# A change to a kernel

A Trainium2 kernel in Tile. Each change is traced through the code before it is run; then its result is given, and at the end why.

## The inputs

From the reference program:

~~~python
kernel_name = 'mk_cond_resid_d1_seqx_r2_c37050'
_drawn_inputs = setup_inputs
def setup_inputs(seed: int=0):
    np.random.seed(seed)
    _w = jnp.asarray
    def _rec_inputs():
        import jax
        import jax.numpy as jnp
        _rk = jax.random.key(seed)
        x = 7.22e-05 + 1 * jax.random.normal(jax.random.fold_in(_rk, 1), (8, 512, 1024), jnp.float32)
        _lenS = 512 - jax.random.randint(jax.random.fold_in(_rk, 7), (8,), 0, max(1, 512 // 4) + 1, jnp.int32)
        _lenS2 = 512 - jax.random.randint(jax.random.fold_in(_rk, 8), (8,), 0, max(1, 512 // 4) + 1, jnp.int32)
        cond_2048 = jax.random.bernoulli(jax.random.fold_in(_rk, 11), 0.5063, (8, 1024)).astype(jnp.float32)
        return (x, cond_2048)
    x, cond_2048 = _rec_inputs()
    def _L0_cond_setup():
        import jax, jax.numpy as jnp
        import numpy as np
        NH = 8
        NEG = -1e+30
        key = jax.random.key(seed)
        k1, k2, k3, k4 = jax.random.split(key, 4)
        B, D, T = (4, 512, 1024)
        x = jax.random.normal(k1, (B, D, T), dtype=jnp.float32)
        mask = jax.random.randint(k2, (B, T), 0, 2).astype(jnp.float32)
        lim = float(np.sqrt(6.0 / (D + D)))
        Wq = jax.random.uniform(k3, (D, D), dtype=jnp.float32, minval=-lim, maxval=lim)
        Wo = jax.random.uniform(k4, (D, D), dtype=jnp.float32, minval=-lim, maxval=lim)
        return {'x': x, 'mask': mask, 'Wq': Wq, 'Wo': Wo}
    _L0_cond_all = _L0_cond_setup()
    _L0_cond_in = {k: v for k, v in _L0_cond_all.items() if k in ('Wq', 'Wo')}
    del _L0_cond_all
    return {'x': x, 'cond_2048': cond_2048, 'L0_cond_Wq': _L0_cond_in['Wq'], 'L0_cond_Wo': _L0_cond_in['Wo']}
def setup_inputs(seed=0):
    import zlib
    import numpy as np
    out = dict(_drawn_inputs(seed))
    spreads = {}
    factors = {}
    for name, (base, spread) in spreads.items():
        noise = np.random.default_rng([zlib.crc32(name.encode()), seed]).standard_normal(out[name].shape)
        drawn = base * np.exp(spread * noise) if base else spread * noise
        out[name] = jnp.asarray(drawn.astype(out[name].dtype))
    for name, factor in factors.items():
        out[name] = (out[name] * factor).astype(out[name].dtype)
    return out
~~~

## The kernel

This version passes the check below. Parts that the changes do not touch are left out, as marked.

~~~python
import math
from collections import defaultdict, deque
from contextlib import ExitStack
import concourse.bass as bass
import concourse.tile as tile
from concourse import mybir
from concourse.masks import make_identity
from concourse._compat import with_exitstack
F32 = mybir.dt.float32
I32 = mybir.dt.int32
AF = mybir.ActivationFunctionType
ALU = mybir.AluOpType
AX = mybir.AxisListType
PSUM = bass.MemoryType.PSUM
DRAM = bass.MemoryType.DRAM
NH = 8
NEG = -1e30
BIG = 3.0e38
Q = 32
SHORT = 536
LONG = 576
TINY = 1e-26
@with_exitstack
def attention_of_all_tokens(ctx, tc, x, mask, out, ident, wqT, woT):
    nc = tc.nc
    B, D, T = x.shape
    P = 128
    DK = D // NH
    SCALE = 1.0 / math.sqrt(DK)
    ND = D // P
    NT = T // P
    NB = 512
    NN = T // NB
    G = NB // P
    A = P // Q
    sb = ctx.enter_context(tc.tile_pool(name="gsb", bufs=2))
    ps = ctx.enter_context(tc.tile_pool(name="gps", bufs=2, space=PSUM))
    dr = ctx.enter_context(tc.tile_pool(name="gdr", bufs=2, space=DRAM))
    def bank(name):
        return ps.tile([P, NB], F32, tag="t", name=name, bufs=4)
    xs, cqs, ncs, npens = {}, {}, {}, {}
    def load_batch(b):
        xs[b] = []
        for c in range(ND):
            xt = sb.tile([P, T], F32, tag="x", name=f"x_{b}_{c}", bufs=ND)
            nc.sync.dma_start(xt, x[b, c * P : (c + 1) * P, :])
            xs[b].append(xt)
    def load_mask(b):
        cq = sb.tile([P, NT], F32, tag="cq", name=f"cq_{b}")
        with nc.allow_non_contiguous_dma(reason="a column of the mask"):
            nc.sync.dma_start(cq, mask[b].rearrange("(t p) -> p t", p=P))
        n = sb.tile([P, NB], F32, tag="nc", name=f"nc_{b}")
# ... lines 53 to 58 left out
        npen = sb.tile([P, T], F32, tag="npen", name=f"npen_{b}")
# ... lines 60 to 63 left out
    def prep_tasks(b, pr):
        nm = f"{b}_{pr}"
        qT = sb.tile([P, T], F32, tag="qT", name=f"qT_{nm}", bufs=1)
        def project(n):
# ... lines 68 to 80 left out
            for h in range(2):
                rows = slice(h * DK, (h + 1) * DK)
                q2 = sb.tile([P, T], F32, tag="q2", name=f"q2_{nm}_{h}", bufs=3)
# ... lines 84 to 86 left out
                k2 = sb.tile([P, NB], F32, tag="k2", name=f"k2_{nm}_{h}", bufs=3)
                nc.gpsimd.tensor_tensor(k2, q2[:, 0:NB], ncs[b], ALU.mult)
                q2s[b, pr, h], k2s[b, pr, h] = q2, k2
        def values():
            v = sb.tile([P, T], F32, tag="v", name=f"v_{nm}", bufs=1)
            nc.vector.transpose(
                v.rearrange("p (j b) -> p b j", j=Q), qT.rearrange("p (b j) -> p b j", j=Q)
            )
            vds[b, pr] = dr.tile([P, T], F32, tag="vd", name=f"vd_{nm}", bufs=3)
            nc.sync.dma_start(vds[b, pr], v)
        return [lambda n=n: project(n) for n in range(NN)] + [values]
    vds = {}
    def spread(b, pr, h):
        if (b, pr) not in vds:
            return
        v4 = sb.tile([P, DK, T // Q], F32, tag="v4", name=f"v4_{b}_{pr}_{h}", bufs=2)
        for a in range(A):
            nc.sync.dma_start(
                v4[a * Q : (a + 1) * Q, :, :].rearrange("i (d j) b -> i d (j b)", d=2),
                vds[b, pr][h * DK : (h + 1) * DK, :].rearrange("(d i) n -> i d n", i=Q),
            )
        v4s[b, pr, h] = v4
    es, rs, sums, ris, tes, rbs, cTs, avs = {}, {}, {}, {}, {}, {}, {}, {}
    def scores(u):
# ... lines 111 to 113 left out
        s = ps.tile([P, T], F32, tag="s", name=f"s_{nm}")
# ... lines 115 to 123 left out
        if c == 0:
            sums[b, pr, h] = sb.tile([P, NT], F32, tag="sum", name=f"sum_{nm}")
            rs[b, pr, h] = sb.tile([P, T // Q, NT, Q], F32, tag="r", name=f"r_{nm}")
        e = sb.tile([P, T], F32, tag="e", name=f"e_{nm}", bufs=3)
        least = sb.tile([P, 1], F32, tag="least", name=f"least_{nm}", bufs=4)
# ... lines 129 to 135 left out
    def turn(u):
        b, pr, h, c = u
        nc.vector.transpose(
            rs[b, pr, h][:, :, c, :], es.pop(u).rearrange("p (b j) -> p b j", j=Q)
        )
    def invert(head):
        ris[head] = sb.tile([P, NT], F32, tag="ri", name="ri_%d_%d_%d" % head)
        nc.vector.reciprocal(ris[head], sums.pop(head))
    def shares(head):
# ... lines 145 to 149 left out
        rt = sb.tile([NT, P], F32, tag="rt", name=f"rt_{nm}")
        nc.scalar.copy(rt, pt[:NT, :P])
        row = dr.tile([NT, P], F32, tag="row", name=f"row_{nm}")
        nc.sync.dma_start(row, rt)
        if h == 0:
            rbs[b, pr] = sb.tile([P, T], F32, tag="rb", name=f"rb_{nm}", bufs=1)
# ... lines 156 to 159 left out
    def attend(head, part):
# ... lines 161 to 180 left out
        if h == 0:
            tes[b, pr] = [
                sb.tile([P, NT, A, Q], F32, tag=f"te{m}", name=f"te{m}_{nm}", bufs=1)
                for m in range(2)
            ]
            cTs[b, pr] = [
                sb.tile([P, NB], F32, tag="cT", name=f"cT_{nm}_{n}", bufs=10) for n in range(NN)
# ... lines 188 to 207 left out
    def output(b, ec, n):
        nm = f"{b}_{ec}_{n}"
        cols = slice(n * NB, (n + 1) * NB)
        xr = sb.tile([P, NB], F32, tag="xr", name=f"xr_{nm}")
# ... lines 212 to 221 left out
        o = sb.tile([P, NB], F32, tag="o", name=f"o_{nm}")
# ... lines 223 to 270 left out
def attention_of_kept_tokens(ctx, tc, x, mask, wq, wo, out, ident, wqT, woT, verdict, flag, NK):
    nc = tc.nc
    B, D, T = x.shape
    P = 128
    DK = D // NH
    SCALE = 1.0 / math.sqrt(DK)
    ND = D // P
    NT = T // P
    NB = 512
    NN = T // NB
    A = P // Q
    K = D // Q
    NQ = 4
    TA = T // A
    NC = -(-LONG // P)
    LAST = NC - 1
    LP = LAST * P
    W = NC * P
    QW = LP + DK
    E = NB // 2
    KK = K // 2
    XW = QW // 2
    HD = D // 2
    RUN = P - P // NT
    assert LP < NK <= LONG == QW and DK == P // 2 and TA == NT * Q and KK * DK == D
    KH, END = NK // 2, NK - LP
    SH = Q if END <= Q else DK
    SW = SH * ND
# ... lines 299 to 301 left out
    sb = ctx.enter_context(tc.tile_pool(name="fsb", bufs=2))
    ps = ctx.enter_context(tc.tile_pool(name="fps", bufs=2, space=PSUM))
    dr = ctx.enter_context(tc.tile_pool(name="fdr", bufs=2, space=DRAM))
    keep = ctx.enter_context(tc.tile_pool(name="keep", bufs=1))
    meaning = keep.tile([P, P], F32, name="meaning")
    key = keep.tile([P, NC], F32, name="key")
    place = keep.tile([P, NC], F32, name="place")
    starts = keep.tile([P, NC], F32, name="starts")
    crossT = keep.tile([P, ND, D], F32, name="crossT")
    kept = keep.tile([P, B], F32, name="kept")
    last_begin = keep.tile([1, NT], I32, name="last_begin")
    means_of = dr.tile([D], F32, name="means_of", bufs=1)
    spots_of = dr.tile([T], F32, name="spots_of", bufs=1)
    block_origin = keep.tile([P, B, NT], I32, name="block_origin")
    pads = keep.tile([P, B, NC], F32, name="pads")
    pens = keep.tile([P, B, NC], F32, name="pens")
    blanks = keep.tile([P, B, NC], F32, name="blanks")
    low = keep.tile([P, 2, LAST], F32, name="low")
    lowest = keep.tile([P, DK], F32, name="lowest")
    sums = [keep.tile([P, 2, NC], F32, name=f"sums_{i}") for i in range(2)]
    ris = [keep.tile([P, Q], F32, name=f"ris_{i}") for i in range(2)]
    homes = [keep.tile([B * NT, P], F32, name=f"home_{i}") for i in range(2)]
    seen = {}
    ranks = dr.tile([B * NT, P], F32, name="ranks", bufs=1)
    places_of = dr.tile([B, T], F32, name="places_of", bufs=1)
    rows_of_x = [dr.tile([T + 1, D], F32, name=f"xd_{b}", bufs=1) for b in range(B)]
    def banks(name, tag="t"):
        return ps.tile([P, 2, NB], F32, tag=tag, name=name, bufs=2 if tag == "s" else 1)
    def flip(to, block, r):
        nc.tensor.matmul(to, block, ident[heads[r], heads[r]], start=True, stop=True)
    behind = mybir.DependencyInfo(mybir.DependencyClass.Sync, mybir.DependencyReason.DATA)
    reads = {}
    def follow(mm, read):
        if read:
            tc.add_manual_dep(mm.ins, read, behind, reason="other row tiles' banks")
# ... lines 337 to 339 left out
    def by_quarters(t):
        return t.rearrange("(k f) (a t) -> a f k t", k=K, a=A)
    def parted(t):
        return t.rearrange("p (h k f) -> p k h f", h=2, f=Q)
    def whole_features(t):
        return t.rearrange("p (k h f) -> p k h f", h=2, f=Q)
    def plain(b):
        return b in (0, B - 1)
    def in_blocks(t, b):
        return t.rearrange(
            "p k (t i) -> p i k t" if plain(b) else "p k (i t) -> p i k t", i=NT
        )
    def by_tokens(t):
        return t.rearrange("(p i) c -> p i c", i=NT)
    def piece(i):
        half, a = divmod(i // 2, A // 2)
        return a + (i % 2) * A // 2, slice(half * K // 2, (half + 1) * K // 2)
    def load_piece(b, i, queue=None):
        a, ks = piece(i)
        if i == 0:
            xs[b] = sb.tile([P, K, TA], F32, tag="x", name=f"x_{b}", bufs=2)
        (queue or (nc.sync, nc.scalar)[i % 2]).dma_start(
            xs[b][a * Q : (a + 1) * Q, ks, :], by_quarters(x[b])[a][:, ks, :]
        )
    def load_natural(b, r, to):
        features = x[b].rearrange("(d p) t -> d p t", d=ND)
        for d in range(ND):
            nc.sync.dma_start(to[:, d, :], features[d][:, r * NB : (r + 1) * NB])
    def turn_first(c, pt, x0):
        for d in range(ND):
            nc.tensor.transpose(
                pt[:, 0, d * P : (d + 1) * P], x0[:, d, c * P : (c + 1) * P], ident
            )
        tag = "oc" if c < 3 else "xin"
        xt = xts[c] = sb.tile([P, D], F32, tag=tag, name=f"xt_0_{c}", bufs=3 if c < 3 else NC)
        nc.scalar.copy(xt, pt[:, 0, :])
    def pack_first(c, pt, at):
        xc = place_columns(0)
# ... lines 378 to 388 left out
    def keep_rows(c):
        rows = sb.tile([P, D], F32, tag="g", name=f"xr_0_{c}", bufs=NT)
        nc.gpsimd.tensor_copy(parted(rows), whole_features(xts.pop(c)))
        nc.gpsimd.dma_start(rows_of_x[0][c * P : (c + 1) * P, :], rows)
    def turn(b, i):
        n = NT // NQ
        xt = sb.tile([P, n, D], F32, tag="xt", name=f"xt_{b}_{i}", bufs=2)
        blocks = in_blocks(xs[b], b)[:, i * n : (i + 1) * n]
        nc.vector.transpose(
            xt.rearrange("p i (h k f) -> p i k h f", h=2, f=Q),
            blocks.rearrange("p i (k h) t -> p i k h t", h=2),
        )
        def store():
            nc.sync.dma_start(by_tokens(rows_of_x[b][:T, :])[:, i * n : (i + 1) * n, :], xt)
        stores[1].append(store)
    def end_rows(b):
        nc.gpsimd.dma_start(rows_of_x[b][T : T + 1, :], seen["zero"])
    def add_features(b, i):
        if i == 0:
            xbars[b] = sb.tile([P, K], F32, tag="xbar", name=f"xbar_{b}")
        ks = slice(i * K // NQ, (i + 1) * K // NQ)
        nc.vector.tensor_reduce(xbars[b][:, ks], xs[b][:, ks, :], axis=AX.X, op=ALU.add)
    def place_ranks(b):
        rank = sb.tile([P, T], F32, tag="rank", name=f"rank_{b}", bufs=1)
        found = sb.tile([P, NC], F32, tag="found", name=f"found_{b}")
        source = sb.tile([P, 2 * NC], I32, tag="source", name=f"source_{b}")
        searches[b] = rank, found, source
    def load_ranks(b, queue=None):
        place_ranks(b)
        (queue or nc.sync).dma_start(
            searches[b][0],
            ranks[b * NT : (b + 1) * NT, :].rearrange("c p -> (c p)").partition_broadcast(P),
        )
    def search(b, i):
        rank, found, source = searches[b]
        junk = sb.tile([P, T], F32, tag="junk", name=f"junk_{b}_{i}", bufs=1)
        col = slice(i, i + 1)
        at = i * DK
        nc.vector.tensor_scalar(
            junk[:, : T - at], rank[:, at:], place[:, col], 0.0, ALU.is_le, ALU.add, accum_out=found[:, col]
        )
    def place_halves(b):
        rank, found, source = searches[b]
        nc.vector.tensor_tensor(found, found, starts, ALU.add)
        nc.vector.tensor_scalar(found, found, 2.0, None, ALU.mult)
        evens, odds = source[:, 0 : 2 * NC : 2], source[:, 1 : 2 * NC - 1 : 2]
        quads = [slice(q * Q, (q + 1) * Q) for q in range(A)]
        for r in range(2):
            low, high = quads[2 * r], quads[2 * r + 1]
            nc.vector.tensor_copy(evens[low], found[low])
            nc.vector.tensor_scalar(evens[high], found[low], 1.0, None, ALU.add)
            nc.vector.tensor_copy(odds[low], found[high, :LAST])
            nc.vector.tensor_scalar(odds[high], found[high, :LAST], 1.0, None, ALU.add)
    def gather(b, i):
        xin = xins[b, i] = sb.tile([P, D], F32, tag="xin", name=f"xin_{b}_{i}", bufs=NC)
# ... lines 444 to 448 left out
        for to, of, at in rows:
# ... lines 450 to 455 left out
    def turn_columns(b, i):
        j = 2 if i < LAST else 1
        xin, xc = xins.pop((b, i))[:, : j * HD], place_columns(b)
        nc.vector.transpose(
            xc[:, :, i * DK : i * DK + j * Q].rearrange("p k (j t) -> p j k t", j=j),
            xin.rearrange("p (j k f) -> p j k f", j=j, f=Q),
        )
    def place_columns(b):
        if b not in xcs:
            if b:
                xcs[b] = sb.tile([P, KK, XW + 1], F32, tag="xc", name=f"xc_{b}", bufs=2)
            else:
                xcs[b] = sb.tile([P, ND, NK + P], F32, tag="xc", name=f"xc_{b}", bufs=2)
        return xcs[b]
    def put_mean(b, pt):
        xc = place_columns(b)
        at = 384
        nc.tensor.matmul(pt[:, 1, at : at + K], meaning, xbars[b], start=True, stop=True)
        def end():
            means = pt[:, 1, at : at + K].rearrange("p (k h) -> p h k", h=2)
            for h in range(2):
                rows = slice(DK + h * Q, DK + (h + 1) * Q)
                nc.vector.tensor_copy(xc[rows, :, KH], means[rows, h, :])
        return end
    qTs, qms, vs, tops, biases, shares, pqs = {}, {}, {}, {}, {}, {}, {}
    def place_queries(pair):
        nm = "%d_%d" % pair
        qTs[pair] = sb.tile([P, QW + 1], F32, tag="qT", name=f"qT_{nm}", bufs=2)
        return qTs[pair]
    def fill_queries(pair, pq):
        nc.scalar.copy(qTs[pair][:, NK : QW + 1], pq[:, 1, KH - (QW - NK) : KH + 1])
    def keep_mean(pair):
        qms[pair] = sb.tile([P, 1], F32, tag="qm", name="qm_%d_%d" % pair, bufs=4)
        nc.vector.tensor_copy(qms[pair], qTs[pair][:, QW : QW + 1])
        if pair[0] == B - 1:
            lasts[pair[1]] = qms[pair]
# ... lines 492 to 546 left out
    def turn_values(pair, pt):
        qT = qTs[pair]
        v = vs[pair] = sb.tile([P, NC, P], F32, tag="v", name="v_%d_%d" % pair, bufs=2)
# ... lines 550 to 556 left out
        def end():
            copy = nc.vector.tensor_copy(
                v[:, :LAST, :].rearrange("p c (h d) -> p h c d", h=2),
                pt[:, :, :E].rearrange("p h (c d) -> p h c d", c=LAST),
            )
            reads["turned"] = copy.ins.name
        return end
    def turn_last_values(pair, pt):
        qT, v = qTs[pair], vs[pair]
        for h in range(2):
            for c in range(2):
                flip(pt[heads[c], h, :DK], qT[heads[h], LP:QW], h)
        def end():
            copy = nc.vector.tensor_copy(
                v[:, LAST, :].rearrange("p (h d) -> p h d", h=2), pt[:, :, :DK]
            )
            reads["values"] = copy.ins.name
        return end
    lasts = {}
    squares = {}
    def square(pair):
        sq = squares[pair] = sb.tile([P, NC, P], F32, tag="sq", name="sq_%d_%d" % pair, bufs=1)
        nc.scalar.activation(sq[:, :LAST, :], vs[pair][:, :LAST, :], AF.Square)
    def top_of(pair):
# ... lines 581 to 583 left out
        lengths = sb.tile([P, 2 * NC], F32, tag="len", name=f"len_{nm}")
# ... lines 585 to 590 left out
        tops[pair] = sb.tile([P, 1], F32, tag="top", name=f"top_{nm}")
        nc.vector.tensor_reduce(tops[pair], lengths, axis=AX.X, op=ALU.max)
    def bias_of(pair, pt):
# ... lines 594 to 600 left out
        m = sb.tile([P, 1], F32, tag="m", name=f"m_{nm}")
# ... lines 602 to 604 left out
        biases[pair] = sb.tile([P, NC], F32, tag="bias", name=f"bias_{nm}")
        nc.vector.tensor_scalar(biases[pair], pens[:, b, :], m, None, ALU.add)
    def blank_share(pair):
        b, pr = pair
        nm = f"{b}_{pr}"
        share = sb.tile([P, NC], F32, tag="share", name=f"share_{nm}")
        nc.scalar.activation(share, biases[pair], AF.Exp)
        nc.vector.tensor_tensor(share, share, blanks[:, b, :], ALU.mult)
        nc.vector.tensor_tensor(share, pads[:, b, :], share, ALU.subtract)
        shares[pair] = share
    es, rbs, cTs, avs, begun = {}, {}, {}, {}, set()
    def scores(pair, c):
        qT, nm = qTs[pair], "%d_%d_%d" % (*pair, c)
        acc = sums[pair[1] % 2]
        if c < LAST:
            e = sb.tile([P, 2, 2, KH], F32, tag="e", name=f"e_{nm}", bufs=4)
# ... lines 621 to 634 left out
        else:
            e = sb.tile([P, 2, KH], F32, tag="el", name=f"el_{nm}")
# ... lines 637 to 679 left out
    def weigh_behind(pair, before, c, read):
        cross = c in (2, 4)
        if c == 0:
            if before:
                weigh(before, LAST - 1, cross, read)
                weigh(before, LAST, cross)
        elif c == 1:
            weigh(pair, 0, cross)
        else:
            weigh(pair, c - 2, cross, read)
            weigh(pair, c - 1, cross)
    def place_contexts(pair):
        cTs[pair] = sb.tile([P, NK], F32, tag="cT", name="cT_%d_%d" % pair, bufs=2 * ND)
        return cTs[pair]
    def by_halves(t):
        return t[:, :NK].rearrange("p (s k) -> p s k", s=2)
    def end_values(pair):
        copy = nc.scalar.copy(by_halves(place_contexts(pair)), avs.pop(pair)[:, :, :KH])
        reads["contexts"] = copy.ins.name
    def end_values_last(pair):
        cT, av = place_contexts(pair), avs.pop(pair)
        for hf in range(2):
            if hf:
                sum_last(pair)
            cols = slice(hf * KH, (hf + 1) * KH)
            nc.vector.tensor_tensor(cT[:, cols], av[:, hf, :KH], rbs[pair][:, cols], ALU.mult)
        nc.vector.tensor_copy(cT[:, NK - 1 : NK], qms.pop(pair))
    def spread(pair, inv, wide=False):
        rb = rbs[pair] = sb.tile([P, W], F32, tag="rb", name="rb_%d_%d" % pair)
        pt = banks("rb_%d" % pair[1], "s" if wide else "t")
        for i in range(NC):
            g, at = divmod(i, LAST)
            if wide:
                nc.tensor.transpose(pt[:, g, at * P : (at + 1) * P], inv[:, i, :], ident)
# ... lines 714 to 723 left out
    def inverses(pair):
        b, pr = pair
        acc, ri = sums[pr % 2], ris[pr % 2]
        nc.vector.tensor_tensor(
            acc, acc, shares.pop(pair).unsqueeze(1).to_broadcast([P, 2, NC]), ALU.add
        )
        nc.vector.tensor_tensor(low, low, acc[:, :, :LAST], ALU.min)
        nc.vector.tensor_scalar(acc[:, :, :LAST], acc[:, :, :LAST], TINY, None, ALU.max)
        inv = ri[:, : 2 * NC].rearrange("p (h c) -> p h c", h=2)
        nc.vector.reciprocal(inv[:, :, :LAST], acc[:, :, :LAST])
        nc.vector.tensor_copy(inv[:, :, LAST], acc[:, :, LAST])
        return inv
    rows = {}
    def widen(pair):
        inv = inverses(pair)
        wide = seen["wide_inv"] = sb.tile([P, NC, P], F32, tag="sq", name="wide_inv", bufs=1)
        nc.vector.tensor_copy(
            wide.rearrange("p c (h d) -> p c h d", h=2),
            inv.rearrange("p h c -> p c h").unsqueeze(3).to_broadcast([P, NC, 2, DK]),
        )
    def invert(pair):
        b, pr = pair
        inverses(pair)
        rt = sb.tile([P, Q], F32, tag="rt", name=f"rt_{b}_{pr}")
        nc.vector.transpose(rt, ris[pr % 2])
        row = rows[pair] = dr.tile([2, NC, A, Q], F32, tag="row", name=f"row_{b}_{pr}")
        for a in range(A):
            nc.sync.dma_start(
                row[:, :, a, :].rearrange("h c j -> (h c) j"), rt[a * Q : a * Q + 2 * NC, :]
            )
    def load_inverses(pair):
        row = rows.pop(pair)
        rb = sb.tile([P, W], F32, tag="rb", name="rb_%d_%d" % pair)
        for h in range(2):
            nc.sync.dma_start(
                rb[h * DK : (h + 1) * DK, :],
                row[h].rearrange("c a j -> (c a j)").partition_broadcast(DK),
            )
        rbs[pair] = rb
    def sum_last(pair):
        rb = rbs[pair]
        end = rb[:, LP : LP + DK]
        nc.vector.tensor_tensor(end, end, rb[:, LP + DK : W], ALU.add)
        nc.vector.tensor_tensor(lowest, lowest, end, ALU.min)
        nc.vector.tensor_scalar(end, end, TINY, None, ALU.max)
        nc.vector.reciprocal(end, end)
    def contexts(pair):
        sum_last(pair)
        cT, rb = cTs[pair], rbs.pop(pair)
        nc.vector.tensor_tensor(cT, cT, rb[:, :NK], ALU.mult)
        nc.vector.tensor_copy(cT[:, NK - 1 : NK], qms.pop(pair))
    ods, gs, wholes, pos = {}, {}, {}, {}
    def place_outputs(b):
        if b not in ods:
            ods[b] = dr.tile([NK, D], F32, tag="od", name=f"od_{b}")
        return ods[b]
# ... lines 780 to 793 left out
    def short_products(po, b, at):
        for pr in range(ND):
            for r in range(2):
                for j in range(P // SH):
                    nc.tensor.matmul(
                        po[j * SH : (j + 1) * SH, r, at : at + SW],
                        cTs[b, pr][heads[r], NK - SH : NK],
                        woT[heads[r], pr, j * SW : (j + 1) * SW],
                        start=(pr == 0),
                        stop=(pr == ND - 1),
                    )
    def place_result(b, i):
        return sb.tile([P, D], F32, tag="oc", name=f"oc_{b}_{i}", bufs=3)
    def store_result(b, i, oc, queue):
        od = place_outputs(b)
        at = places[i] if b < B - 1 else slice(i * P, min((i + 1) * P, NK))
# ... lines 810 to 812 left out
        for j in range(P // SH):
# ... lines 814 to 817 left out
            for h in range(max(1, 2 * SW // D)):
                g, k = divmod(j * SW // Q + h * KK, KK)
                n = min(SW // Q, KK)
                queue.dma_start(
# ... lines 822 to 824 left out
    def output(b, i, sweep, read=None):
        if sweep == 0:
            pos[b, i] = banks("po_%d_%d" % (b, i))
        products(pos[b, i], b, i, sweep, read)
        if sweep == 0:
            return
        oc = place_result(b, i)
        nc.scalar.copy(oc.rearrange("p (s e) -> p s e", s=2), pos.pop((b, i))[:, :, :E])
        store_result(b, i, oc, nc.gpsimd)
    def short_output(b, po, at):
        oc = place_result(b, LAST)
        half = sb.tile([P, E], F32, tag="short", name=f"short_{b}", bufs=1)
        nc.vector.tensor_copy(half[:, :SW], po[:, 0, at : at + SW])
        nc.vector.tensor_tensor(oc[:, :SW], half[:, :SW], po[:, 1, at : at + SW], ALU.add)
        store_result(b, LAST, oc, nc.gpsimd)
    partials = {}
    def whole_products(po, b, i, first, last):
        for pr in range(first, last):
# ... lines 843 to 846 left out
            for j in range(P // n):
# ... lines 848 to 853 left out
                )
    def whole_output(b, chunks):
        po = banks("po_%d_%d" % (b, chunks[0]))
        for j, i in enumerate(chunks):
            whole_products(po[:, j, :], b, i, 0, ND)
        for j, i in enumerate(chunks):
            n = D if i < LAST else SW
            oc = place_result(b, i)
            nc.scalar.copy(oc[:, :n], po[:, j, :n])
            store_result(b, i, oc, nc.gpsimd)
    def mean_output(b, pt):
# ... lines 865 to 873 left out
        mean = keep.tile([P, SW], F32, name="mean")
        nc.scalar.copy(mean, pt[:, :SW])
        by = means_of.rearrange("(k h f) -> h k f", h=2, f=Q)
        for j in range(P // SH):
            h, k = divmod(j * SW // Q, KK)
            row = mean[j * SH : j * SH + 1, :].rearrange("o (k f) -> o k f", f=Q)
            nc.gpsimd.dma_start(by[h, k : k + SW // Q, :].unsqueeze(0), row)
    def load_means(b):
        for i in range(NT):
            g = sb.tile([P, D], F32, tag="g", name=f"g_{b}_{i}", bufs=NT)
            nc.gpsimd.dma_start(g[RUN : RUN + 1, :], means_of.rearrange("(o c) -> o c", o=1))
            gs[b, i] = g
    def begin_outputs(b, chunks):
        po = banks("pa_%d_%d" % (b, chunks[0]))
        if len(chunks) == 1:
            mean_output(b, po[:, 1, :])
        for j, i in enumerate(chunks):
            whole_products(po[:, j, :], b, i, 0, ND - 1)
        for j, i in enumerate(chunks):
            n = D if i < LAST else SW
            pa = sb.tile([P, D], F32, tag="xin", name=f"pa_{b}_{i}", bufs=NC)
# ... lines 895 to 899 left out
            partials[i] = pa
    def end_outputs(b, chunks, tag):
        po = banks("po_%d_%d" % (b, chunks[0]), tag)
        for j, i in enumerate(chunks):
            whole_products(po[:, j, :], b, i, ND - 1, ND)
        def end():
            for j, i in enumerate(chunks):
                oc = partials.pop(i)
                if i < LAST:
                    at = whole_features(oc)
                    nc.vector.tensor_tensor(at, parted(po[:, j, :]), at, ALU.add)
                else:
                    nc.vector.tensor_tensor(oc[:, :SW], po[:, j, :SW], oc[:, :SW], ALU.add)
                store_result(b, i, oc, nc.scalar if i < LAST else nc.sync)
        return end
    def load_rows(b, i):
        g = sb.tile([P, D], F32, tag="g", name=f"g_{b}_{i}", bufs=NT)
        nc.sync.dma_start(g, by_tokens(rows_of_x[b][:T, :])[:, i, :])
        gs[b, i] = g
    def finish_blocks(b, i):
        if i == 0:
            wholes[b] = sb.tile([P, K, TA], F32, tag="x", name=f"whole_{b}", bufs=2)
        nc.vector.transpose(
            in_blocks(wholes[b], b)[:, i].rearrange("p (k h) t -> p k h t", h=2),
            parted(gs.pop((b, i))),
        )
    def store_whole(b, i):
        a, ks = piece(i)
        queue = nc.scalar if i % 2 and b < B - 2 else nc.sync
        queue.dma_start(
            by_quarters(out[b])[a][:, ks, :], wholes[b][a * Q : (a + 1) * Q, ks, :]
        )
    def load_spots():
        wide = seen["spots"] = sb.tile([P, T], F32, tag="rank", name="spots", bufs=1)
        nc.sync.dma_start(wide, spots_of.partition_broadcast(P))
    def find_spots(first, last):
        if first == 0:
            seen["hot"] = sb.tile([P, NT, P], F32, tag="junk", name="hot_last", bufs=1)
        for i in range(first, last):
            nc.vector.tensor_scalar(
                seen["hot"][:, i, :],
                seen["spots"][:, i * P : (i + 1) * P],
                key[:, 0:1],
                None,
                ALU.is_equal,
            )
    def load_begins():
        seen["begins"] = [
            nc.values_load(
                last_begin[0:1, i : i + 1],
                engines=[mybir.EngineType.SP, mybir.EngineType.Activation],
                min_val=0,
                max_val=min(i * P, NK - RUN),
                skip_runtime_bounds_check_because="counts of ones in the tokens ahead, and the minimum is taken on the chip",
            )
            for i in range(NT)
        ]
    def fetch_last(b):
        for i in range(NT):
            rows = ods[b][0 : min(i * P + RUN, NK), :]
            at = seen["begins"][i]
            (nc.sync, nc.scalar)[i % 2].dma_start(
                gs[b, i][:RUN, :], rows[bass.ds(at, RUN), :] if i else rows[:RUN, :]
            )
    def fetch(b, i):
        nc.gpsimd.indirect_dma_start(
            out=gs[b, i],
            out_offset=None,
            in_=ods[b],
            in_offset=bass.IndirectOffsetOnAxis(ap=block_origin[:, b, i : i + 1], axis=0),
            compute_op=ALU.add,
        )
    residual = []
    def load_residual(r):
        t = sb.tile([P, ND, NK + 1], F32, tag="xc", name=f"residual_{r}", bufs=2)
        load_natural(B - 1, r, t[:, :, :NB])
        residual.append(t)
    def finish_tokens(b, i):
        r, at = divmod(i * P, NB)
        xr = residual[r][:, :, at : at + P]
        pt = banks(f"o_{b}_{i}", ("t", "av", "s", "s")[i % 4])
# ... lines 981 to 993 left out
    def issue_stores():
        for store in stores[1]:
            store()
        stores[1] = stores[0]
        stores[0] = []
    pairs = [(b, pr) for b in range(B) for pr in range(ND)]
    def load_weights(w, nm, queue=None):
        weights[nm] = []
        for e in range(ND):
            t = sb.tile([P, D], F32, tag="g", name=f"{nm}_{e}", bufs=NT)
            (queue or nc.sync).dma_start(t, w[e * P : (e + 1) * P, :])
            weights[nm].append(t)
    def turn_weights(pt, first):
        for d in range(2):
            for e in range(ND):
                at = (first + d) * P
                nc.tensor.transpose(
                    pt[:, d, e * P : (e + 1) * P], weights["wq"][e][:, at : at + P], ident
                )
        nc.scalar.copy(wqT[:, first : first + 2, :], pt)
# ... lines 1014 to 1027 left out
    def early():
        BC = B * NT
        mrow = keep.tile([BC, P], F32, name="mrow")
        nc.sync.dma_start(mrow, mask.rearrange("b (c p) -> (b c) p", p=P))
        given = keep.tile([BC, P], F32, name="given")
        rowed = seen["rowed"] = keep.tile([BC, P], F32, name="rowed")
# ... lines 1034 to 1039 left out
        x0 = seen["x0"] = sb.tile([P, ND, T], F32, tag="x", name="x_0", bufs=2)
# ... lines 1041 to 1047 left out
        ones = keep.tile([P, P], F32, name="ones")
        nc.gpsimd.memset(ones, 1.0)
        upto = seen["upto"] = keep.tile([P, P], F32, name="upto")
        before = seen["before"] = keep.tile([BC, B, NT], F32, name="before")
        both = keep.tile([BC, 2 * NT + B], F32, name="both")
        same = both[:, 2 * NT :]
        middle = keep.tile([BC, 2], F32, name="middle")
        def where(t, src, pattern, op, base, mult):
            nc.gpsimd.affine_select(
                t, src, pattern=pattern, compare_op=op, fill=0.0, base=base, channel_multiplier=mult
            )
# ... lines 1059 to 1065 left out
        count = keep.tile([P, P], F32, name="count")
# ... lines 1067 to 1081 left out
        isone = keep.tile([BC, P], F32, name="isone")
        totals = keep.tile([BC, 2], F32, name="totals")
        spread = keep.tile([BC, 2, P], F32, name="spread")
        odd = keep.tile([BC, P + 1], F32, name="odd")
# ... lines 1086 to 1092 left out
        mcol = keep.tile([P, NT], F32, name="mcol")
# ... lines 1094 to 1102 left out
        spot = keep.tile([P, NT], F32, name="spot")
        begin = keep.tile([1, NT], I32, name="begin")
        nc.vector.tensor_scalar(begin, counts[0:1, :NT], float(NK), None, ALU.min)
        nc.vector.tensor_tensor(spot, ranked, mcol, ALU.mult)
        hot = seen["hot"] = sb.tile([P, NT, P], F32, tag="xt", name="hot", bufs=2)
# ... lines 1108 to 1127 left out
        plain_rows = sb.tile([BC, P], F32, tag="junk", name="plain_rows", bufs=1)
# ... lines 1129 to 1138 left out
        def reckon():
            most = keep.tile([P, 2], F32, name="most")
            nc.tensor.matmul(
                fits[:, B : B + 1], spread[:, 1, :], ones[:BC, 0:1], start=True, stop=True
            )
            nc.vector.tensor_scalar(most[:, 1:2], fits[:, B : B + 1], float(T), None, ALU.mult)
            nc.vector.tensor_reduce(most[:, 0:1], kept, axis=AX.X, op=ALU.max)
            nc.vector.tensor_tensor(most[:, 0:1], most[:, 0:1], most[:, 1:2], ALU.add)
            nc.vector.tensor_scalar(verdict, most[:, 0:1], float(2 * T), None, ALU.min)
            nc.vector.tensor_scalar(most[:, 1:2], most[:, 0:1], float(NK), None, ALU.is_lt)
            nc.vector.tensor_copy(lowest, most[:, 1:2].to_broadcast([P, DK]))
            nc.vector.memset(low, 1.0)
        def pad():
            nc.vector.tensor_scalar(key[DK:P, LAST:NC], key[DK:P, LAST:NC], float(-DK), None, ALU.add)
            for b in range(B):
                nc.vector.tensor_scalar(pads[:, b, :], key, kept[:, b : b + 1], None, ALU.is_ge)
            nc.vector.tensor_scalar(pens, pads, NEG, None, ALU.mult)
        def zero():
            within = keep.tile([P, Q], F32, name="within")
# ... lines 1158 to 1167 left out
            seen["zero"] = keep.tile([1, D], F32, name="zero")
            nc.vector.memset(seen["zero"], 0.0)
        halves = seen["halves"] = keep.tile([P, NN, ND], F32, name="halves")
        tiles = {}
        def add_first(c):
            r, d = divmod(c, ND)
            junk = sb.tile([P, W], F32, tag="rb", name=f"junk_{c}")
            nc.scalar.activation(
                junk[:, :NB],
                x0[:, d, r * NB : (r + 1) * NB],
                AF.Copy,
                accum_out=halves[:, r, d : d + 1],
            )
# ... lines 1181 to 1214 left out
    def rank_rows(step):
        BC = B * NT
        rowed = seen["rowed"]
        if step == "totals":
            total = sb.tile([BC, 1], F32, tag="total", name="row_totals", bufs=1)
            nc.vector.tensor_reduce(total, rowed, axis=AX.X, op=ALU.add)
            wide = seen["wide"] = sb.tile([BC, P], F32, tag="junk", name="row_spread", bufs=1)
            nc.vector.tensor_copy(wide, total.to_broadcast([BC, P]))
        elif step == "turned":
            pt = seen["row_t"] = banks("row_t", "s")
            nc.tensor.transpose(pt[:, 0, :BC], rowed, ident[:BC, :BC])
            turned = seen["turned"] = sb.tile([P, BC], F32, tag="turned", name="row_turned", bufs=1)
            nc.vector.tensor_copy(turned, pt[:, 0, :BC])
        else:
# ... lines 1229 to 1237 left out
            rank = seen["rank"] = sb.tile([BC, P], F32, tag="rank_rows", name="rank_rows", bufs=1)
            nc.vector.tensor_copy(rank, pt[:BC, 1, :P])
            nc.gpsimd.dma_start(ranks, rank)
    def place_all():
        mrow, rank = seen["rowed"], seen["rank"]
        home, wrap = homes
        nc.vector.tensor_scalar(home, rank, float(-NK), None, ALU.add)
        nc.vector.tensor_tensor(home, home, mrow, ALU.mult)
        nc.vector.tensor_scalar(home, home, float(NK - 1 + END), None, ALU.add)
        nc.vector.tensor_scalar(wrap, home, float(NK), float(-NK), ALU.is_ge, ALU.mult)
        nc.vector.tensor_tensor(home, home, wrap, ALU.add)
        nc.vector.tensor_scalar(home, home, float(NK - 1), None, ALU.min)
        nc.sync.dma_start(places_of.rearrange("b (c p) -> (b c) p", p=P), home)
    def place_spots():
        mrow, rank = seen["rowed"], seen["rank"]
# ... lines 1253 to 1258 left out
        nc.vector.tensor_tensor(home, home, mrow, ALU.mult)
        nc.vector.tensor_scalar(home, home, float(RUN), None, ALU.add)
        nc.sync.dma_start(
            spots_of.rearrange("(c p) -> c p", p=P), home[(B - 1) * NT :, :]
        )
    def load_places():
        placed = sb.tile([P, B, NT], F32, tag="rt", name="placed")
        with nc.allow_non_contiguous_dma(reason="tokens of each partition"):
            nc.sync.dma_start(placed, places_of.rearrange("b (p i) -> p b i", i=NT))
        seen["placed"] = placed
    def turn_places():
        nc.vector.tensor_copy(block_origin, seen["placed"])
    crossed = range(ND + 1, (B - 1) * ND + 1)
    def plan():
        todo = defaultdict(list)
        def put(at, task, *args, rank=0):
            todo[at].append((rank, task, args))
        def middle(ahead):
            turn_values(ahead, banks("v_%d_%d" % ahead))()
        extra = {}
        def begin_end(ahead, mean, short):
            pt = extra[ahead] = banks("x_%d_%d" % ahead, "s")
            ends = [turn_last_values(ahead, pt)]
            if mean:
                ends.append(put_mean(mean, pt))
            if short is not None:
                short_products(pt, short, P)
            for end in ends:
                end()
            if short is not None:
                short_output(short, pt, P)
            top_of(ahead)
        def end_end(pair):
            bias_of(pair, extra.pop(pair))
            blank_share(pair)
        means, shorts = {}, {}
        for n in range(1, B):
            m = n - 2
            if n == 1:
                loads = []
                turns = [None, None, (0, 0, 0), (0, 0, 1)]
                finds = [(0, 0, 0), (0, 0, 1), (0, 0, 2), (0, 1, 0), (0, 1, 1)]
                feats = [(0, 0, 2), (0, 1, 1), (0, 1, 1), (0, 1, 2)]
                pulls = [(0, 1, 3), (0, 1, 4), (0, 1, 4), (0, 2, 0), (0, 2, 0)]
                turned = [(0, 2, 2), (0, 2, 3), (0, 2, 3), (0, 2, 4), (0, 2, 4)]
            elif n == 2:
                loads = [(0, 0, 2)] * (2 * A)
                turns = [(0, 2, 0), (0, 2, 1), (0, 3, 0), (0, 3, 1)]
                finds = [(0, 2, 1), (0, 3, 0), (0, 3, 1), (0, 3, 2), (1, 0, 0)]
                feats = [(0, 3, 2), (0, 3, 2), (1, 0, 1), (1, 0, 1)]
            else:
                slots = [(m - 1, i // NC, i % NC) for i in range(ND * NC)]
                loads = [slots[10 + 2 * (i // 2)] for i in range(2 * A)]
                turns = [(m, 0, 0), (m, 0, 2), (m, 1, 0), (m, 1, 2)]
                finds = [(m, 2, 0), (m, 2, 1), (m, 3, 0), (m, 3, 1), (m + 1, 0, 0)]
                feats = [(m, 0, 1), (m, 0, 2), (m, 1, 1), (m, 1, 2)]
            if n > 1:
                pulls = [(n - 1, 0, 1 + i) for i in range(LAST)] + [(n - 1, 1, 0)]
                turned = [(n - 1, 1, 1), (n - 1, 1, 2), (n - 1, 1, 3), (n - 1, 2, 0), (n - 1, 2, 1)]
                put((m, 1, 4), load_ranks, n, rank=2)
            means[n - 1, 2] = n
            for i, at in enumerate(loads):
                put(at, load_piece, n, i, nc.gpsimd if n == 2 else None, rank=1)
            for i, at in enumerate(turns):
                if at:
                    put(at, turn, n, i, rank=20)
            for i, at in enumerate(feats):
                put(at, add_features, n, i, rank=21)
            for i in range(NC):
                put(finds[i], search, n, i, rank=18)
                put(pulls[i], gather, n, i - 1 if i else LAST, rank=2)
                put(turned[i], turn_columns, n, i - 1 if i else LAST, rank=17)
            put(finds[LAST], place_halves, n, rank=18)
        for b in range(B - 2):
            shorts[b + 2, 0] = b
        for p, (b, pr) in enumerate(pairs[:-1]):
            ahead = pairs[p + 1]
            if p:
                put((b, pr, 0), project, ahead, 0, rank=6)
                put((b, pr, 1), project, ahead, 1, "contexts", rank=11)
            else:
                put((b, pr, 0), project, ahead, 1, "bias", rank=6)
            put((b, pr, 2), middle, ahead, rank=6 if p in crossed else 11)
            put((b, pr, 3), square, ahead, rank=11)
            put(
                (b, pr, 4),
                begin_end,
                ahead,
                means.get((b, pr)),
                shorts.get((b, pr)),
                rank=-2,
            )
            put((b, pr, 4), end_end, ahead, rank=7 if p in crossed else 11)
        for b in range(B - 1):
            m = b + 2
            slots = [(m, i // NC, i % NC) for i in range(ND * NC)]
            if b < B - 2:
                for i in range(LAST - 1):
                    put((b + 1, i + 1, 3), output, b, i, 0, rank=6)
                    put((b + 1, i + 1, 4), output, b, i, 1, "values", rank=6)
                put((m, 0, 3), output, b, LAST - 1, 0, rank=6)
                put((m, 0, 4), output, b, LAST - 1, 1, "values", rank=6)
                firsts, fetches = slots[4:12], slots[7:15]
                ends = [(2, 2), (2, 2), (2, 2), (3, 0), (3, 1), (3, 2), (3, 2), (3, 2)]
                if b == B - 3:
                    firsts, fetches = slots[:NT], [slots[7 + i // 2] for i in range(NT)]
                    ends = [(1, 4), (2, 0), (2, 0), (2, 1), (2, 1), (2, 2), (2, 2), (2, 3)]
                ends = [(m, *at) for at in ends]
                if b < B - 3:
                    sends = [(m, 3, 4), (m + 1, 0, 1), (m + 1, 0, 3), (m + 1, 1, 0)]
                else:
                    sends = [(m, 2, 4), (m, 3, 0), (m, 3, 1), (m, 3, 2)]
                sends = [sends[i // 2] for i in range(2 * A)]
            else:
                m = B - 1
                for i, at in enumerate([(1, 2), (1, 3), (1, 4), (2, 2)]):
                    chunks = (i,) if i < LAST - 1 else (LAST - 1, LAST)
                    put((m, *at), whole_output, b, chunks, rank=6 if at[1] == 4 else 13)
                firsts = [(2, 0), (2, 1), (2, 1), (2, 2), (2, 2), (2, 3), (2, 3), (2, 4)]
                firsts = [(m, *at) for at in firsts]
                fetches = [(2, 4)] * 2 + [(3, i // 2) for i in range(6)]
                fetches = [(m, *at) for at in fetches]
                ends = [(m, 3, 1 + i // 2) for i in range(NT)]
                sends = [(m, 3, 4)] * NT
            for i in range(NT):
                put(firsts[i], load_rows, b, i, rank=1)
                put(fetches[i], fetch, b, i, rank=3)
            for i, at in enumerate(ends):
                put(at, finish_blocks, b, i, rank=22)
            for i, at in enumerate(sends):
                put(at, store_whole, b, i, rank=4 if b < B - 2 else 30)
        last = B - 1
        put((last, 1, 3), load_residual, 0, rank=8)
        put((last, 2, 3), load_residual, 1, rank=8)
        put((1, 2, 2), place_spots, rank=20)
        put((last, 0, 2), load_spots, rank=1)
        for i in range(2):
            put((last, 0, 3 + i), find_spots, i * NT // 2, (i + 1) * NT // 2, rank=20)
        put((1, 2, 2), load_begins, rank=1)
        put((last, 3, 2), begin_outputs, last, (0, LAST), rank=11)
        put((last, 3, 3), begin_outputs, last, (1, 2), rank=11)
        put((last, 3, 4), begin_outputs, last, (3,), rank=11)
        put((last, 3, 4), load_means, last, rank=40)
        put((last, 3, 4), widen, pairs[-1], rank=21)
        for d in range(ND):
            put((0, d, 4), turn_outputs, d, rank=6)
        put((0, 1, 1), place_all, rank=1)
        put((0, 1, 3), load_places, rank=1)
        put((0, 2, 1), turn_places, rank=1)
        for b in range(2, B):
            put((0, 2, b % NC), end_rows, b, rank=2)
        return todo
    def late():
        nc.vector.tensor_scalar(place[DK:P, :], place[DK:P, :], float(KH - DK), None, ALU.add)
        xbar = keep.tile([P, ND], F32, name="xbar_0")
        nc.vector.tensor_tensor(xbar, seen["halves"][:, 0], seen["halves"][:, 1], ALU.add)
        nc.vector.tensor_scalar(xcs[0][:, :, NK], xbar, 1.0 / T, None, ALU.mult)
        project_first(pairs[0], lambda: rank_rows("ranks"))
        load_ranks(1)
        for i in range(2):
            turn(1, i)
            issue_stores()
        issue_stores()
        for c in range(NT // 2):
            keep_rows(c)
        end_rows(1)
        load_weights(wo, "wo")
        for c in range(NT // 2, NT):
            keep_rows(c)
        for r in range(2):
            nc.sync.dma_start(crossT[heads[r], :, :], wqT[heads[1 - r], :, :])
        pt = banks("v_0_0", "s")
        turn_values(pairs[0], pt)()
        square(pairs[0])
        pt = banks("x_0_0", "s")
        turn_last_values(pairs[0], pt)()
        project(pairs[1], 0)
        top_of(pairs[0])
        bias_of(pairs[0], pt)
        blank_share(pairs[0])
        todo = plan()
        inv = None
        for p, pair in enumerate(pairs):
            b, pr = pair
            before = pairs[p - 1] if p else None
            second = pairs[p - 2] if p > 1 else None
            final = p + 1 == len(pairs)
            for c in range(NC):
                tasks = sorted(todo[b, pr, c], key=lambda t: t[0])
                def run(low, high):
                    for rank, task, args in tasks:
                        if low <= rank < high:
                            task(*args)
                run(-9, 0)
                scores(pair, c)
                run(0, 1)
                run(5, 10)
                read = "scores"
                if final and c > 2:
                    read = "partials"
                elif not final and c > 1 and (p or c > 2):
                    read = ("queries", "turned", "values")[c - 2]
                    if c == 3 and p in crossed:
                        read = "scores"
                weigh_behind(pair, before, c, read)
                if c == 0 and before:
                    end_values(before)
                    if final:
                        inv = inverses(before)
                    else:
                        invert(before)
                if c == 1 and before and not final:
                    load_inverses(before)
                run(1, 5)
                if c == 1:
                    keep_mean(pair)
                if c == 1 and second:
                    contexts(second)
                if final and c == 1:
                    spread(before, inv)
                    contexts(before)
                run(10, 99)
                issue_stores()
        last = pairs[-1]
        spread(last, seen["wide_inv"], True)
        weigh_behind(None, last, 0, "partials")
        end_values_last(last)
        ends = [
            end_outputs(B - 1, chunks, tag)
            for chunks, tag in (((0, 1), "s"), ((LAST, 2), "s"), ((3,), "av"))
        ]
        for end in ends:
            end()
        fetch_last(B - 1)
        pt = banks("worst_t", "t")
        def warm(n):
            for _ in range(n):
                nc.tensor.matmul(pt[:, 1, :D], ident, woT[:, 0, :], start=True, stop=True)
        warm(3)
        worst = sb.tile([P, 2], F32, tag="worst", name="worst")
# ... lines 1499 to 1505 left out
        one = sb.tile([1, 1], F32, tag="one", name="one")
# ... lines 1507 to 1513 left out
def turn_all_weights(ctx, tc, weights, ident):
    nc = tc.nc
    P, ND, D = weights[0][1].shape
    sb = ctx.enter_context(tc.tile_pool(name="wsb", bufs=2 * ND))
    ps = ctx.enter_context(tc.tile_pool(name="wps", bufs=2, space=PSUM))
    for k, (w, wT) in enumerate(weights):
        rows = []
        for e in range(ND):
            t = sb.tile([P, D], F32, tag="w", name=f"w_{k}_{e}")
            nc.sync.dma_start(t, w[e * P : (e + 1) * P, :])
            rows.append(t)
        for d in range(ND):
            pt = ps.tile([P, D], F32, tag="wt", name=f"wt_{k}_{d}")
# ... lines 1527 to 1540 left out
):
    nc = tc.nc
    B, D, T = x.shape
    P = 128
    ND = D // P
    const = ctx.enter_context(tc.tile_pool(name="const", bufs=1))
    ident = const.tile([P, P], F32, name="ident")
    wqT = const.tile([P, ND, D], F32, name="wqT")
    woT = const.tile([P, ND, D], F32, name="woT")
    verdict = const.tile([P, 1], I32, name="verdict")
    flag = const.tile([1, 1], I32, name="flag")
    def attempt(n):
        with ExitStack() as pools:
            early, late = attention_of_kept_tokens(
                pools, tc, x, mask, wq, wo, out, ident, wqT, woT, verdict, flag, n
            )
            with tc.manual_schedule():
                early()
                late()
# ... lines 1560 to 1569 left out
_INS = ['x', 'cond_2048', 'L0_cond_Wq', 'L0_cond_Wo']
_OUTS = [((8, 512, 1024), 'float32')]
def kernel(**inputs):
# ... lines 1573 to 1579 left out
    for name in _INS:
        a = _np.ascontiguousarray(inputs[name])
        arrays[f"in_{name}_dram"] = a
        args.append(nc.dram_tensor(f"in_{name}_dram", a.shape, _mybir.dt.from_np(a.dtype), kind="ExternalInput").ap())
    for i, (shape, dtype) in enumerate(_OUTS):
        dt = _mybir.dt.from_np(_np.dtype(dtype))
        args.append(nc.dram_tensor(f"out_{i}_dram", shape, dt, kind="ExternalOutput").ap())
# ... lines 1587 to 1592 left out
~~~

## The check

Each version is built for the chip and then run in the instruction-level simulator with its race detector on. The run must end, and the outputs must be finite and agree with the reference within bounds. A version can fail by a data race, a semaphore race, a deadlock, NaN or inf, wrong values, a read of memory that it has not written, or a refusal by the build. The simulator fills memory that was never written with NaN and refuses most reads of bytes that still belong to an earlier tile. Tile gives a tile its slot at its first write; tiles of one tag take their slots in the order in which the code first writes them, while other ready work may be reordered; a deadlock over slots is found when the kernel is built.

## Change 1, to the kernel above

~~~diff
--- before.py
+++ after.py
@@ -1361,25 +1361,24 @@
                 firsts, fetches = slots[4:12], slots[7:15]
                 ends = [(2, 2), (2, 2), (2, 2), (3, 0), (3, 1), (3, 2), (3, 2), (3, 2)]
                 if b == B - 3:
-                    firsts, fetches = slots[:NT], [slots[7 + i // 2] for i in range(NT)]
-                    ends = [(1, 4), (2, 0), (2, 0), (2, 1), (2, 1), (2, 2), (2, 2), (2, 3)]
+                    firsts, fetches = slots[:NT], [slots[6 + (i + 1) // 3] for i in range(NT)]
+                    ends = [(1, 2), (1, 3), (1, 3), (1, 3), (1, 4), (1, 4), (2, 0), (2, 0)]
                 ends = [(m, *at) for at in ends]
                 if b < B - 3:
                     sends = [(m, 3, 4), (m + 1, 0, 1), (m + 1, 0, 3), (m + 1, 1, 0)]
                 else:
-                    sends = [(m, 2, 4), (m, 3, 0), (m, 3, 1), (m, 3, 2)]
+                    sends = [(m, 2, 1), (m, 2, 2), (m, 2, 3), (m, 2, 4)]
                 sends = [sends[i // 2] for i in range(2 * A)]
             else:
                 m = B - 1
-                for i, at in enumerate([(1, 2), (1, 3), (1, 4), (2, 2)]):
+                for i, at in enumerate([(1, 2), (1, 3), (1, 4), (2, 0)]):
                     chunks = (i,) if i < LAST - 1 else (LAST - 1, LAST)
                     put((m, *at), whole_output, b, chunks, rank=6 if at[1] == 4 else 13)
-                firsts = [(2, 0), (2, 1), (2, 1), (2, 2), (2, 2), (2, 3), (2, 3), (2, 4)]
+                firsts = [(1, 4), (1, 4), (2, 0), (2, 0), (2, 1), (2, 1), (2, 2), (2, 2)]
                 firsts = [(m, *at) for at in firsts]
-                fetches = [(2, 4)] * 2 + [(3, i // 2) for i in range(6)]
-                fetches = [(m, *at) for at in fetches]
-                ends = [(m, 3, 1 + i // 2) for i in range(NT)]
-                sends = [(m, 3, 4)] * NT
+                fetches = [(m, *divmod(12 + i // 2, NC)) for i in range(NT)]
+                ends = [(m, *divmod(14 + (i + 1) // 2, NC)) for i in range(NT)]
+                sends = [(m, 3, 3)] * NT
             for i in range(NT):
                 put(firsts[i], load_rows, b, i, rank=1)
                 put(fetches[i], fetch, b, i, rank=3)
~~~

### Trace

1. Hunks in order, with B=8, ND=4, NT=8, NC=5, LAST=4, A=4.
 - b=5 (`b == B - 3`, m=7): `fetches` and `ends` move; touches tag "g" (8 slots), `ods[5]`, tag "x" (2 slots).
 - b=5 `sends`: (7,2,4)..(7,3,2) become (7,2,1)..(7,2,4).
 - b=6: the fourth `whole_output`, chunks (3,4), moves from (7,2,2) to (7,2,0); touches PSUM tag "t", tag "oc", `ods[6]`.
 - b=6: `firsts`, `fetches`, `ends`, `sends` move earlier; same "g" and "x" tags, `ods[6]`, `out[6]`.

2. b=5 fetches. `slots[6 + (i + 1) // 3]` for i=0..7 gives offsets 0,0,1,1,1,2,2,2, hence (7,1,1) twice, (7,1,2) three times, (7,1,3) three times. Loads are `slots[:NT]`: i=0 at (7,0,0), i=6 at (7,1,1), i=7 at (7,1,2). Does a fetch precede its load? i=6 fetches at (7,1,3), i=7 too, and i=4 loads at (7,0,4) and fetches at (7,1,2). None does.
 Is `ods[5]` written by then? `put((m, 0, 4), output, b, LAST - 1, 1, "values", rank=6)` is the last full chunk, and `shorts[b + 2, 0] = b` puts the short one at (7,0,4), rank -2. Both stand ahead of (7,1,1) in the code, so Tile sees the writes before the gather reads.

3. b=5 ends: i=0 (1,2); i=1,2,3 (1,3); i=4,5 (1,4); i=6,7 (2,0), all rank 22. Fetches for i=0,1 are at (1,1), for i=2,3,4 at (1,2), for i=5,6,7 at (1,3). Each `gs.pop((b, i))` follows its fetch. Stores begin at (7,2,1), rank 4 since 5 < 6, after the last end at (7,2,0). `store_whole` therefore reads a completely written `wholes[5]`.

4. Tag "x", two slots. `whole_5` is first written at (7,1,2). Which tile must go? `whole_3` was stored at (5,3,4)..(6,1,0), long before; `whole_4`, stored up to (7,1,0), is the other. `whole_6` is first written at (7,2,4), where `whole_4` has been stored. No store needed for a release lies later in the code than the write that needs it.

5. Tag "g", eight slots. b=6 loads: i=0,1 (1,4); 2,3 (2,0); 4,5 (2,1); 6,7 (2,2), rank 1. The g_5 tiles they replace finish at (1,2),(1,3); (1,3),(1,3); (1,4),(1,4); (2,0),(2,0). Each is earlier in the code. `load_means` at (7,3,4), rank 40, needs the g_6 tiles freed: ends are `divmod(14 + (i + 1) // 2, NC)`, i=0 at (2,4), i=1,2 (3,0), i=3,4 (3,1), i=5,6 (3,2), i=7 (3,3). All earlier.

6. b=6 fetches: `divmod(12 + i // 2, NC)` gives (2,2),(2,2),(2,3),(2,3),(2,4),(2,4),(3,0),(3,0). Loads precede: i=6,7 load at (2,2) and fetch at (3,0). Ends follow: i=1 fetched (2,2), ended (3,0); i=7 fetched (3,0), ended (3,3). Sends at (3,3) have rank 30 (6 is not below B-2), after rank 22. The last chunk of `ods[6]` is written at (7,2,0), before (7,2,2). Data order is sound.

7. Operands of the moved `whole_output(6, (3, 4))`. It reads `cTs[6, pr]` for four pairs. `contexts(second)` runs at c==1 with second = pairs[p-2], so (6,3) is finished at (7,1,1). The contexts are ready at (7,2,0). The "oc" tiles rotate through three slots and each is stored at once.

8. PSUM of that call. `po = banks("po_%d_%d" % (b, chunks[0]))` takes the default tag "t", and `bufs=2 if tag == "s" else 1` gives it one slot of two banks. Who else holds "t" around (7,2,0)? The pair (7,2) is p=30, still inside `pairs[:-1]`, so `put((b, pr, 0), project, ahead, 0, rank=6)` and `put((b, pr, 1), project, ahead, 1, "contexts", rank=11)` apply with ahead=(7,3). The moved call has rank 13 because at[1] is 0. The sequence is: project sweep 0 at (2,0) rank 6, `whole_output` at (2,0) rank 13, project sweep 1 at (2,1) rank 11. The old place, (2,2) rank 13, came after sweep 1 and after `middle` at rank 11 (p=30 is not in `crossed` = 5..28), whose `turn_values(...)()` evacuates at once.

9. Does sweep 0 leave a PSUM tile open? The body of `project` is left out. Printed lines bear on it: `pqs` is a dictionary beside `qTs`; `fill_queries(pair, pq)` reads `pq[:, 1, ...]`, a two-bank shape; and `output`, split into sweeps 0 and 1 in the same manner, keeps `pos[b, i]` from one to the next.
 Could such a tile lie elsewhere? Four "s" banks, two "t" and two more for "av" make the eight that the Trainium skill's PSUM page gives. `scores` writes e of [2, 2, KH] for c < LAST, four half-rows of at most 288 floats, thus four banks: apparently both "s" tiles. A pq in "s" across `scores(pair, 1)` would not fit. `avs.pop(pair)` in `end_values(before)` comes at c==0 after rank 6, so "av" is occupied when sweep 0 runs. "t" remains.

10. Is any other "t" user printed between sweep 0 and sweep 1 of a pair? `output` sits at c=3 and c=4, `middle` at c=2, earlier `whole_output` calls at (1,2),(1,3),(1,4). `begin_end` names "s" explicitly, and `spread(before, inv)` with "t" at c==1 runs only for the final pair, which has no project; other pairs take inverses through DRAM. The old jump from (1,4) to (2,2) left exactly that interval free.

11. Consequence if pq is open. The new po's first matmul needs the only "t" slot. That slot is released by the copy of pq, which follows sweep 1's matmuls. Those are later on TensorE, and `tc.manual_schedule()` governs the order here; the Trainium skill's PSUM page states that matmuls start and complete in program order. po waits for pq's release, and the release waits for matmuls behind po. A cycle over slots is found at the build.

12. Remaining places: shapes, dtypes and engines are unchanged, and the two-transpose DMA hazard is not involved. No new name is read.

13. Weighing. Steps 2 to 7 close with explicit positions. The one exposed place is step 8: `whole_output` in a one-slot tag between the two project sweeps. The lines of `project` that would settle it are unseen, but the printed bank budget and `pqs` lean to an open tile, hence to a slot deadlock at the build. If sweep 0 evacuates its own tile, the version would run correctly, the riskiest access then being the fetch of `ods[6]` at (7,2,2), closed by the write at (7,2,0).

Verdict before the run: it deadlocks (chance of passing: 30 in 100).

### Result

The version deadlocked.

~~~text
DeadlockException: Deadlock detected!
Tile po_6_3_8845 (needed by I-8846, InstMatmult from kernel.py::848) is waiting for a slot of tag 't' of pool 'fps' (bufs=1); all of that tag's slots are held by pq_7_3_8802.
Tile residual_1_8996 (needed by I-8997, InstDMACopy from kernel.py::367) is waiting for a slot of tag 'xc' of pool 'fsb' (bufs=2); all of that tag's slots are held by residual_0_8700, xc_7_7537.
If the tiles on a line above must be live at the same time, raise bufs= for their tag or give some of them another tag.
  line 1586, in kernel: with _tile.TileContext(nc) as tc:
~~~

## Trying a fix

Steps 8 and 11 found it: po_6_3 at (7,2,0), rank 13, needs the one tag 't' slot that pq_7_3 holds between project's sweeps. residual_1 only queues behind that cycle. Position (7,2,1), rank 13, follows sweep 1 at rank 11 and still precedes the ods[6] fetches.

~~~diff
--- before.py
+++ after.py
@@ -1372,5 +1372,5 @@
             else:
                 m = B - 1
-                for i, at in enumerate([(1, 2), (1, 3), (1, 4), (2, 0)]):
+                for i, at in enumerate([(1, 2), (1, 3), (1, 4), (2, 1)]):
                     chunks = (i,) if i < LAST - 1 else (LAST - 1, LAST)
                     put((m, *at), whole_output, b, chunks, rank=6 if at[1] == 4 else 13)
~~~

After sweep 1 the pq tile likely has all its readers, so po_6_3 can take the slot and free it before middle at (7,2,2), rank 11. The first ods[6] fetch, (7,2,2) rank 3, still follows all its writes. The xc_7 slot should clear before residual_1. The new risk is an unseen copy of pq_7_3 issued after the sweep 1 call, or a PSUM ordering between row tiles; the earlier position (7,1,2), just behind middle, is a close parallel. Chance of passing: 87 in 100.

The patched version passed the check.

The pass confirms that (7,2,1), rank 13, lies outside the open interval of tag 't', and that `residual_1` needed no edit of its own. The release of `pq_7_3` by the end of sweep 1 was a guess at left-out lines. The patched version, which was not run on a chip, cures the fault for the check. It gives up one step of the move to (7,2,0). The other moved positions passed only together, and no other printed place needs mending.

## Why change 1 failed

A tile keeps its slot until its last access, read or write, has finished, and `banks` gives any tag but "s" `bufs=1`. At (7,2,0) the matmuls of `whole_output` stood ahead of those of sweep 1 on TensorE, so each tile waited for the other. A task that takes a tile of 't' and evacuates it itself must therefore be issued before `project` sweep 0 or after sweep 1. The slot count comes from the code and the holder from the message. Before the change, (7,2,2) at rank 13 came after sweep 1 and after `middle`, which evacuates its own tile.

On a chip. The build stops while the instructions are being ordered, so no program exists and nothing reaches a chip.

The trace in hindsight. The verdict was right. Steps 8 to 11 decided it, and they hold. Step 9 rested on left-out lines of `project` and `scores` and inferred the open tile from the bank budget and `pqs`; the message settles it by naming the holder. The conditional end of step 13, that sweep 0 might evacuate its own tile, is thereby ruled out. The trace did not foresee the second line of the message; `load_residual` at `(last, 2, 3)` is untouched by the change and stands in the patched version too, which passed.

To carry over. When a task that takes a PSUM tile of a one-slot tag is moved in a plan, list which two-part tasks hold that tag open from one step to the next, and check by step and rank that the new place does not fall between their parts.
